# A change to a kernel

A Trainium2 kernel in Tile. Each change is traced through the code before it is run; then its result is given, and at the end why.

## The inputs

From the reference program:

~~~python
kernel_name = 'mk_conv_preact_d2_conv_nchw32_f4a4f8'
def setup_inputs(seed: int = 0):
    np.random.seed(seed)
    _w = jnp.asarray
    def _rec_inputs():
        import jax
        import jax.numpy as jnp
        _gk = jax.random.key(seed)
        x = 0.007807 + 0.1251 * jax.random.normal(jax.random.fold_in(_gk, 1), (32, 32, 128, 128), jnp.float32)
        return x
    x = _rec_inputs()
    def _L0_conv_setup():
        import jax, jax.numpy as jnp
        import numpy as np
        NUM_ITER = 5
        B_S, C, N_C = (32, 32, 128)
        key = jax.random.key(seed)
        X = jax.random.normal(key, (B_S, C, N_C, N_C), dtype=jnp.float32)
        A = jnp.einsum('bcij,bckj->bcik', X, X) / N_C
        A = A + 0.001 * jnp.eye(N_C, dtype=jnp.float32)
        return {'A': A}
    _L0_conv_all = _L0_conv_setup()
    _L0_conv_in = {k: v for k, v in _L0_conv_all.items() if k in ()}
    del _L0_conv_all
    def _L1_conv_setup():
        import jax, jax.numpy as jnp
        import numpy as np
        M1 = 32
        M2 = 32
        key = jax.random.key(seed)
        k1, k2, k3 = jax.random.split(key, 3)
        in_ch, out_ch = (32, 32)
        scale = 1.0 / (in_ch * out_ch)
        x = jax.random.normal(k1, (8, in_ch, 256, 256), dtype=jnp.float32)
        weights1 = scale * jax.random.uniform(k2, (in_ch, out_ch, M1, M2), dtype=jnp.float32)
        weights2 = scale * jax.random.uniform(k3, (in_ch, out_ch, M1, M2), dtype=jnp.float32)
        return {'x': x, 'weights1': weights1, 'weights2': weights2}
    _L1_conv_all = _L1_conv_setup()
    _L1_conv_in = {k: v for k, v in _L1_conv_all.items() if k in ('weights1', 'weights2', )}
    del _L1_conv_all
    return {
        "x": x,
        "L1_conv_weights1": _L1_conv_in["weights1"],
        "L1_conv_weights2": _L1_conv_in["weights2"],
    }
~~~

## The kernel

This version passes the check below. Lines that stand in the diff are not repeated here, as marked.

~~~python
from contextlib import ExitStack
import concourse.bass as bass
import concourse.tile as tile
from concourse import mybir
from concourse.masks import make_identity
from concourse._compat import with_exitstack
F32 = mybir.dt.float32
AF = mybir.ActivationFunctionType
ALU = mybir.AluOpType
AX = mybir.AxisListType
PSUM = bass.MemoryType.PSUM
DRAM = bass.MemoryType.DRAM
P = 128
B = 32
# ... lines 15 to 362 stand in the diff
    n = np.arange(P)
# ... lines 364 to 390 stand in the diff
~~~

## The check

Each version is built for the chip and then run in the instruction-level simulator with its race detector on. The run must end, and the outputs must be finite and agree with the reference within bounds. A version can fail by a data race, a semaphore race, a deadlock, NaN or inf, wrong values, a read of memory that it has not written, or a refusal by the build. The simulator fills memory that was never written with NaN and refuses most reads of bytes that still belong to an earlier tile. Tile gives a tile its slot at its first write; tiles of one tag take their slots in the order in which the code first writes them, while other ready work may be reordered; a deadlock over slots is found when the kernel is built.

## Change 1, to the kernel above

~~~diff
--- before.py
+++ after.py
@@ -15,348 +15,462 @@
 C = 32
 G = 16
 LANES = 4
-NSTEPS = 5
+GROUPS = (26, 6)
+QA = 3 + 12 ** (1 / 3)
+QR = 2 * QA - 9
+QD = 39 / QA
 EPS = 1e-5
-KIN = 16
+K = 64
+KK = 16
 L = 32
-T_FH = slice(0, 128)
-T_FW = slice(128, 192)
-T_IW = slice(192, 448)
-T_IH = slice(448, 576)
+T_FW = slice(0, 64)
+T_FH = slice(64, 192)
+T_IH = slice(192, 448)
+T_IW = slice(448, 576)
 T_COLS = 576
 @with_exitstack
 def conv_preact_kernel(
     ctx: ExitStack,
     tc: tile.TileContext,
     x: bass.AP,
-    w1: bass.AP,
-    w2: bass.AP,
+    xt_in: bass.AP,
+    wk: bass.AP,
     table: bass.AP,
     out: bass.AP,
 ):
     nc = tc.nc
     const = ctx.enter_context(tc.tile_pool(name="const", bufs=1))
     dram = ctx.enter_context(tc.tile_pool(name="dram", bufs=1, space=DRAM))
-    spec = ctx.enter_context(tc.tile_pool(name="spec", bufs=1))
     tab = const.tile([P, T_COLS], F32, name="tab")
     nc.sync.dma_start(out=tab, in_=table)
     ident = const.tile([P, P], F32, name="ident")
     make_identity(nc, ident)
-    eye15 = const.tile([P, 4, P], F32, name="eye15")
-    for j in range(4):
-        nc.vector.tensor_scalar_mul(eye15[:, j, :], ident, 1.5)
+    eyes = {}
+    for name, f in (("eye15", 1.5), ("eye_d", QD), ("eye_q", 36 / 16)):
+        eyes[name] = const.tile([P, 4, P], F32, name=name)
+        for j in range(4):
+            nc.vector.tensor_scalar_mul(eyes[name][:, j, :], ident, f)
     avg_mean = const.tile([P, P], F32, name="avg_mean")
     nc.vector.memset(avg_mean, -1.0 / 512)
     avg_q = const.tile([P, P], F32, name="avg_q")
     nc.vector.memset(avg_q, 1.0 / (P * P))
+    avg_v = const.tile([P, 1], F32, name="avg_v")
+    nc.vector.memset(avg_v, 0.5 / (P * P))
+    avg_0 = const.tile([P, 1], F32, name="avg_0")
+    nc.vector.memset(avg_0, -P * P / 512)
     mid = [dram.tile([P, C, P], F32, name=f"mid{b}", tag=f"mid{b}") for b in range(B)]
-    xs = spec.tile([P, KIN, L, B], F32, name="xs")
-    with ExitStack() as phase:
-        xp = phase.enter_context(tc.tile_pool(name="xp", bufs=3))
-        up = phase.enter_context(tc.tile_pool(name="up", bufs=1))
-        nsp = phase.enter_context(tc.tile_pool(name="nsp", bufs=8))
-        small = phase.enter_context(tc.tile_pool(name="small", bufs=2))
-        ps_ns = phase.enter_context(tc.tile_pool(name="ps_ns", bufs=5, space=PSUM))
-        ps_ax = phase.enter_context(tc.tile_pool(name="ps_ax", bufs=2, space=PSUM))
-        ps_st = phase.enter_context(tc.tile_pool(name="ps_st", bufs=1, space=PSUM))
-        def root(v, n, tag, f=1.0):
-            s0 = small.tile([P, n], F32, tag=f"{tag}_s0", name=f"{tag}_s0")
-            nc.scalar.activation(s0, v, AF.Sqrt, scale=1.0 / (f * f))
-            q = small.tile([P, n], F32, tag=f"{tag}_q", name=f"{tag}_q")
-            nc.vector.reciprocal(q, s0)
-            nc.vector.tensor_mul(q, q, v)
-            nc.vector.scalar_tensor_tensor(q, q, 1.0 / (f * f), s0, ALU.mult, ALU.add)
-            s = small.tile([P, n], F32, tag=f"{tag}_s", name=f"{tag}_s")
-            nc.vector.tensor_scalar_mul(s, q, 0.5 * f)
-            return s
-        def stats(st, tag):
-            f = st.rearrange("p (g c) (e t) -> p g (c e) t", c=2, t=3)
-            ms = small.tile([P, G], F32, tag=f"{tag}_ms", name=f"{tag}_ms")
-            nc.vector.tensor_reduce(ms, f[:, :, :, 1], AX.X, ALU.add)
-            pm = ps_st.tile([P, 64], F32, tag="st", name=f"{tag}_pm")
-            nc.tensor.matmul(pm[:, 0:G], avg_mean, ms, start=True, stop=True)
-            nm = small.tile([P, G], F32, tag=f"{tag}_nm", name=f"{tag}_nm")
-            nc.vector.tensor_copy(nm, pm[:, 0:G])
-            d = small.tile([P, G, 4], F32, tag=f"{tag}_d", name=f"{tag}_d")
-            nc.vector.tensor_tensor(
-                d, f[:, :, :, 1], nm[:, :, None].to_broadcast([P, G, 4]), ALU.add
-            )
-            nc.vector.tensor_mul(d, d, d)
-            nc.vector.scalar_tensor_tensor(
-                d, d, 64.0, f[:, :, :, 2], ALU.mult, ALU.add
-            )
-            q = small.tile([P, C], F32, tag=f"{tag}_qs", name=f"{tag}_qs")
-            nc.vector.tensor_reduce(
-                q, d.rearrange("p g (c e) -> p (g c) e", e=2), AX.X, ALU.add
-            )
-            pq = ps_st.tile([P, 64], F32, tag="st", name=f"{tag}_pq")
-            nc.tensor.matmul(pq[:, 0:C], avg_q, q, start=True, stop=True)
-            return nm, pq[:, 0:C]
-        def prep(b, made):
-            xt = xp.tile([P, C, P], F32, tag="xt", name=f"xt{b}")
-            for i in range(4):
-                nc.sync.dma_start(
-                    out=xt[:, 8 * i : 8 * i + 8, :],
-                    in_=x[b, 8 * i : 8 * i + 8].rearrange("c h w -> h c w"),
-                )
-            yield
-            st = small.tile([P, C, 6], F32, tag="a_st", name=f"a_st{b}")
-            for c in range(C):
-                nc.vector.bn_stats(st[:, c, :], xt[:, c, :])
-                if c % 8 == 7:
+    xs = [dram.tile([KK, P, n, 32], F32, name=f"xs{i}", tag=f"xs{i}") for i, n in enumerate(GROUPS)]
+    od = [
+        dram.tile([n, 2, K, 16, L], F32, name=f"od{i}", tag=f"od{i}") for i, n in enumerate(GROUPS)
+    ]
+    where = [(i, b) for i, n in enumerate(GROUPS) for b in range(n)]
+    sets = ctx.enter_context(tc.tile_pool(name="sets", bufs=1))
+    stp = ctx.enter_context(tc.tile_pool(name="stp", bufs=2))
+    up = ctx.enter_context(tc.tile_pool(name="up", bufs=1))
+    sp = ctx.enter_context(tc.tile_pool(name="sp", bufs=2))
+    small = ctx.enter_context(tc.tile_pool(name="small", bufs=2))
+    modes = ctx.enter_context(tc.tile_pool(name="modes", bufs=1))
+    inv = ctx.enter_context(tc.tile_pool(name="inv", bufs=1))
+    ps_ns = ctx.enter_context(tc.tile_pool(name="ps_ns", bufs=5, space=PSUM))
+    ps_ax = ctx.enter_context(tc.tile_pool(name="ps_ax", bufs=3, space=PSUM))
+    wts = [modes.tile([P, 4, 4, 4, C], F32, name=f"wt{i}") for i in range(3)]
+    xks = [modes.tile([P, B, 32], F32, name=f"xk{i}") for i in range(2)]
+    for t in wts + xks:
+        nc.gpsimd.memset(t, 0.0)
+    def bank(pool=None):
+        if pool is None:
+            pool = ps_ax
+        return pool.tile([P, 4, P], F32, tag="ps", name="ps")
+    def root(v, n, tag, f=1.0):
+        s0 = small.tile([P, n], F32, tag=f"{tag}_s0", name=f"{tag}_s0")
+        nc.scalar.activation(s0, v, AF.Sqrt, scale=1.0 / (f * f))
+        q = small.tile([P, n], F32, tag=f"{tag}_q", name=f"{tag}_q")
+        nc.vector.reciprocal(q, s0)
+        nc.vector.tensor_mul(q, q, v)
+        nc.vector.scalar_tensor_tensor(q, q, 1.0 / (f * f), s0, ALU.mult, ALU.add)
+        s = small.tile([P, n], F32, tag=f"{tag}_s", name=f"{tag}_s")
+        nc.vector.tensor_scalar_mul(s, q, 0.5 * f)
+        return s
+    def moments(st, tag):
+        f = st.rearrange("p (g c) (e t) -> p g (c e) t", c=2, t=3)
+        ms = small.tile([P, G], F32, tag=f"{tag}_ms", name=f"{tag}_ms")
+        nc.vector.tensor_reduce(ms, f[:, :, :, 1], AX.X, ALU.add)
+        pm = bank()[:, 0, 0:G]
+        nc.tensor.matmul(pm, avg_mean, ms, start=True, stop=True)
+        nm = small.tile([P, G], F32, tag=f"{tag}_nm", name=f"{tag}_nm")
+        nc.vector.tensor_copy(nm, pm)
+        d = small.tile([P, G, 4], F32, tag=f"{tag}_d", name=f"{tag}_d")
+        nc.vector.tensor_tensor(
+            d, f[:, :, :, 1], nm[:, :, None].to_broadcast([P, G, 4]), ALU.add
+        )
+        nc.vector.tensor_mul(d, d, d)
+        nc.vector.scalar_tensor_tensor(d, d, 64.0, f[:, :, :, 2], ALU.mult, ALU.add)
+        return ms, nm, d
+    def prep(b, made):
+        st = small.tile([P, C, 6], F32, tag="a_st", name=f"a_st{b}")
+        tiles = []
+        def load(i):
+            t = stp.tile([P, 8, P], F32, tag="xs", name=f"xs{b}_{i}")
+            nc.sync.dma_start(out=t, in_=xt_in[b, :, 8 * i : 8 * i + 8, :])
+            tiles.append(t)
+        load(0)
+        yield
+        for i in range(4):
+            if i < 3:
+                load(i + 1)
+            for c in range(8):
+                nc.vector.bn_stats(st[:, 8 * i + c, :], tiles[i][:, c, :])
+                if c % 4 == 3:
                     yield
-            nm, pq = stats(st, "a")
-            yield
-            v = small.tile([P, C + G], F32, tag="a_v", name=f"a_v{b}")
-            nc.vector.tensor_copy(v[:, 0:C], pq)
-            vg = small.tile([P, G], F32, tag="a_vg", name=f"a_vg{b}")
-            nc.vector.tensor_reduce(
-                vg, v[:, 0:C].rearrange("p (g c) -> p g c", c=2), AX.X, ALU.add
-            )
-            nc.vector.tensor_scalar(v[:, C:], vg, 0.5, EPS, ALU.mult, ALU.add)
-            s = root(v, C + G, "a_r")
-            inv = small.tile([P, C + G], F32, tag="a_inv", name=f"a_inv{b}")
-            nc.vector.reciprocal(inv, s)
-            yield
-            sc = small.tile([P, C], F32, tag="a_sc", name=f"a_sc{b}")
-            nc.vector.tensor_scalar_mul(sc, inv[:, 0:C], 1.0 / P)
-            n = small.tile([P, G, 2], F32, tag="a_n", name=f"a_n{b}")
-            nc.vector.tensor_tensor(
-                n,
-                s[:, 0:C].rearrange("p (g c) -> p g c", c=2),
-                inv[:, C:, None].to_broadcast([P, G, 2]),
+        _, nm, d = moments(st, "a")
+        q = small.tile([P, C], F32, tag="a_qs", name=f"a_qs{b}")
+        nc.vector.tensor_reduce(
+            q, d.rearrange("p g (c e) -> p (g c) e", e=2), AX.X, ALU.add
+        )
+        pq = bank()[:, 0, 0:C]
+        nc.tensor.matmul(pq, avg_q, q, start=True, stop=True)
+        v = small.tile([P, C + G], F32, tag="a_v", name=f"a_v{b}")
+        nc.vector.tensor_copy(v[:, 0:C], pq)
+        yield
+        vg = small.tile([P, G], F32, tag="a_vg", name=f"a_vg{b}")
+        nc.vector.tensor_reduce(
+            vg, v[:, 0:C].rearrange("p (g c) -> p g c", c=2), AX.X, ALU.add
+        )
+        nc.vector.tensor_scalar(v[:, C:], vg, 0.5, EPS, ALU.mult, ALU.add)
+        s = root(v, C + G, "a_r")
+        inv = small.tile([P, C + G], F32, tag="a_inv", name=f"a_inv{b}")
+        nc.vector.reciprocal(inv, s)
+        yield
+        sc = small.tile([P, C], F32, tag="a_sc", name=f"a_sc{b}")
+        nc.vector.tensor_scalar_mul(sc, inv[:, 0:C], 1.0 / P)
+        n = small.tile([P, G, 2], F32, tag="a_n", name=f"a_n{b}")
+        nc.vector.tensor_tensor(
+            n,
+            s[:, 0:C].rearrange("p (g c) -> p g c", c=2),
+            inv[:, C:, None].to_broadcast([P, G, 2]),
+            ALU.mult,
+        )
+        nn = small.tile([P, C], F32, tag="a_nn", name=f"a_nn{b}")
+        nc.vector.tensor_scalar_mul(nn, n.rearrange("p g c -> p (g c)"), float(P))
+        sn = root(nn, C, "a_t")
+        scr = small.tile([P, C], F32, tag="a_scr", name=f"a_scr{b}")
+        nc.vector.tensor_scalar_mul(scr, sc, QR)
+        off = small.tile([P, G, 2], F32, tag="a_off", name=f"a_off{b}")
+        nc.vector.tensor_tensor(
+            off,
+            scr.rearrange("p (g c) -> p g c", c=2),
+            nm[:, :, None].to_broadcast([P, G, 2]),
+            ALU.mult,
+        )
+        made[b] = (nm, sc, sn, scr, off.rearrange("p g c -> p (g c)"))
+        yield
+    def four(tag, bufs):
+        return sets.tile([P, 4, P], F32, tag=tag, name=tag, bufs=bufs)
+    def taken(ps, tag, bufs=4, f=1.0):
+        t = four(tag, bufs)
+        if f == 1.0:
+            nc.scalar.copy(t, ps)
+        else:
+            nc.scalar.mul(t, ps, f)
+        return t
+    def plus(ps, f, t, tag, bufs=4):
+        s = four(tag, bufs)
+        nc.vector.scalar_tensor_tensor(s, ps, f, t, ALU.mult, ALU.add)
+        return s
+    def products(lhsT, rhs):
+        ps = bank(ps_ns)
+        for j in range(4):
+            nc.tensor.matmul(ps[:, j, :], lhsT[:, j, :], rhs[:, j, :], start=True, stop=True)
+        return ps
+    def transposed(t, pool=None):
+        ps = bank(pool)
+        for j in range(4):
+            nc.tensor.transpose(ps[:, j, :], t[:, j, :], ident)
+        return ps
+    raw = {}
+    def fetch(b, g):
+        xt, t = four("xt", 11), four("b", 7)
+        nc.sync.dma_start(out=xt, in_=xt_in[b, :, 4 * g : 4 * g + 4, :])
+        nc.sync.dma_start(out=t, in_=x[b, 4 * g : 4 * g + 4].rearrange("c h w -> h c w"))
+        raw[b, g] = xt, t
+    def staged(b, g, nm, sc, sn, scr, off):
+        chans = range(4 * g, 4 * g + 4)
+        m = four("x", 6)
+        xt, mb = raw.pop((b, g))
+        for j, c in enumerate(chans):
+            nc.gpsimd.tensor_scalar(
+                m[:, j, :],
+                xt[:, j, :],
+                nm[:, c // 2 : c // 2 + 1],
+                sc[:, c : c + 1],
+                ALU.add,
                 ALU.mult,
             )
-            nn = small.tile([P, C], F32, tag="a_nn", name=f"a_nn{b}")
-            nc.vector.tensor_scalar_mul(nn, n.rearrange("p g c -> p (g c)"), float(P))
-            sn = root(nn, C, "a_t")
-            made[b] = (xt, nm, sc, sn)
+            nc.scalar.activation(
+                mb[:, j, :],
+                mb[:, j, :],
+                AF.Identity,
+                bias=off[:, c : c + 1],
+                scale=scr[:, c : c + 1],
+            )
+        r = four("r", 6)
+        nc.gpsimd.tensor_tensor(r, mb, eyes["eye_d"], ALU.add)
+        return xt, m, mb, r
+    def quartic(m, mb, r):
+        v = plus(products(mb, m), -1 / (QA * QR), m, "v")
+        yield
+        w = plus(transposed(v, ps_ns), -QA, r, "w", 3)
+        yield
+        q = plus(products(v, w), -QA / 16, eyes["eye_q"], "q")
+        yield
+        return q
+    def newton(g, sn, xt, m, mb, r):
+        q = yield from quartic(m, mb, r)
+        y = taken(products(q, m), "y")
+        yield
+        m = taken(products(q, y), "m")
+        yield
+        mb = taken(transposed(m, ps_ns), "mb", 3, QR)
+        r = four("r", 6)
+        nc.gpsimd.tensor_tensor(r, mb, eyes["eye_d"], ALU.add)
+        yield
+        q = yield from quartic(m, mb, r)
+        pw, py = products(q, m), products(q, y)
+        w, y = taken(pw, "t"), taken(py, "y4", 3)
+        yield
+        t = plus(products(w, q), -0.5, eyes["eye15"], "t")
+        yield
+        ps = products(t, y)
+        for j in range(4):
+            c = 4 * g + j
+            nc.vector.scalar_tensor_tensor(
+                xt[:, j, :], ps[:, j, :], sn[:, c : c + 1], xt[:, j, :], ALU.mult, ALU.add
+            )
+        yield
+    def forward(b, q, u, st, pair):
+        ps = bank()
+        for i, xt in enumerate(pair):
+            nc.tensor.matmul(ps[64 * i : 64 * i + 64], tab[:, T_FW], xt, start=True, stop=True)
+        sw = four("sw", 2)
+        nc.scalar.copy(sw, ps)
+        for i, xt in enumerate(pair):
+            nc.sync.dma_start(out=mid[b][:, 8 * q + 4 * i : 8 * q + 4 * i + 4, :], in_=xt)
+        yield
+        ps = transposed(sw)
+        for i in range(2):
+            c = 8 * q + 4 * i
+            nc.scalar.copy(
+                u[:, :, :, c : c + 4].rearrange("h s l c -> h (s l) c"),
+                ps[:, :, 64 * i : 64 * i + 64].rearrange("h c m -> h m c"),
+            )
+        yield
+        for i, xt in enumerate(pair):
+            for j in range(4):
+                nc.vector.bn_stats(st[:, 8 * q + 4 * i + j, :], xt[:, j, :])
             yield
-        def bank(pool, tag):
-            return pool.tile([P, 4, P], F32, tag=tag, name=tag)
-        def three_less(ps, tag, bufs):
-            t = nsp.tile([P, 4, P], F32, tag=tag, name=tag, bufs=bufs)
-            nc.vector.scalar_tensor_tensor(t, ps, -0.5, eye15, ALU.mult, ALU.add)
-            return t
-        def taken(ps, tag, bufs):
-            t = nsp.tile([P, 4, P], F32, tag=tag, name=tag, bufs=bufs)
-            nc.scalar.copy(t, ps)
-            return t
-        def products(lhsT, rhs):
-            ps = bank(ps_ns, "ns")
+    def spectrum(b, u, st):
+        uv = u.rearrange("h s (t e l) c -> h s e t (l c)", e=2, l=4)
+        ps = bank()
+        for s in range(2):
+            for e in range(2):
+                nc.tensor.matmul(
+                    ps[64 * e : 64 * e + 64],
+                    tab[:, T_FH.start + s * K : T_FH.start + (s + 1) * K],
+                    uv[:, s, e],
+                    start=(s == 0),
+                    stop=(s == 1),
+                )
+        z = four("sw", 2)
+        nc.scalar.copy(z, ps)
+        yield
+        ms, _, d = moments(st, "b")
+        yield
+        q = small.tile([P, G], F32, tag="b_qs", name=f"b_qs{b}")
+        nc.vector.tensor_reduce(q, d, AX.X, ALU.add)
+        qr = small.tile([P, 4, G, 2], F32, tag="b_qr", name=f"b_qr{b}")
+        nc.vector.tensor_copy(qr, q[:, None, :, None].to_broadcast([P, 4, G, 2]))
+        mr = small.tile([P, G, 2], F32, tag="b_mr", name=f"b_mr{b}")
+        nc.vector.tensor_copy(mr, ms[:, :, None].to_broadcast([P, G, 2]))
+        pv = bank()[:, 0, :]
+        nc.tensor.matmul(
+            pv[:, 0:1], qr.rearrange("p l g c -> p (l g c)"), avg_v, start=True, stop=True
+        )
+        nc.tensor.matmul(
+            pv[0:C, 1:2], mr.rearrange("p g c -> p (g c)"), avg_0, start=True, stop=True
+        )
+        v = small.tile([P, 2], F32, tag="b_v", name=f"b_v{b}")
+        nc.vector.tensor_scalar(v[:, 0:1], pv[:, 0:1], 1.0, EPS, ALU.mult, ALU.add)
+        nc.vector.tensor_copy(v[0:C, 1:2], pv[0:C, 1:2])
+        yield
+        s = root(v[:, 0:1], 1, "b_r", 256.0)
+        r = small.tile([P, 1], F32, tag="b_inv", name=f"b_inv{b}")
+        nc.vector.reciprocal(r, s)
+        yield
+        ps = transposed(z)
+        spec = sp.tile([P, KK, 4, 8], F32, tag="spec", name=f"spec{b}")
+        nc.scalar.activation(
+            spec.rearrange("p k q t -> p t q k"),
+            ps.rearrange("p t (e q k) -> p (t e) q k", e=2, q=4),
+            AF.Identity,
+            scale=r,
+        )
+        nc.vector.scalar_tensor_tensor(
+            spec[0:C, 0, 0, 0:1], v[0:C, 1:2], r[0:C], spec[0:C, 0, 0, 0:1], ALU.mult, ALU.add
+        )
+        yield
+        i, j = where[b]
+        nc.sync.dma_start(
+            out=xs[i][:, :, j, :].rearrange("k p m -> p k m"),
+            in_=spec.rearrange("p k q t -> p k (q t)"),
+        )
+        yield
+    def mode_products(i):
+        n = GROUPS[i]
+        def load(step):
+            kk, h = divmod(step, 2)
+            wt = wts[step % 3]
+            for l4 in range(4):
+                rows = slice(32 * l4, 32 * l4 + 32)
+                nc.sync.dma_start(out=wt[rows, l4], in_=wk[kk, h, rows])
+            if not h:
+                nc.sync.dma_start(out=xks[kk % 2][:, 0:n, :], in_=xs[i][kk])
+        load(0)
+        load(1)
+        for step in range(2 * KK):
+            yield
+            kk, h = divmod(step, 2)
+            wt, xk = wts[step % 3], xks[kk % 2]
+            if step + 2 < 2 * KK:
+                load(step + 2)
+            if not h:
+                om = modes.tile([P, C, L], F32, tag="om", name=f"om{i}_{kk}", bufs=2)
+            pm = bank()
+            for t in range(4):
+                for q in range(4):
+                    nc.tensor.matmul(
+                        pm[32 * q : 32 * q + 32, t, :],
+                        xk[:, :, 8 * q + 4 * h + t],
+                        wt[:, :, q, t, :],
+                        start=True,
+                        stop=True,
+                    )
+            src = pm.rearrange("p t (l o) -> p o (t l)", l=4)
+            dst = om[:, :, 16 * h : 16 * h + 16]
+            nc.scalar.copy(dst, src)
+            if h:
+                yield
+                for q in range(4):
+                    nc.sync.dma_start(
+                        out=od[i][:, :, KK * q + kk],
+                        in_=om[32 * q : 32 * q + n].rearrange("b (e o) l -> b e o l", e=2),
+                    )
+        yield
+    def inverse(b):
+        g, n = where[b]
+        ob = inv.tile([P, 16, L], F32, tag="ob", name=f"ob{b}", bufs=2)
+        nc.sync.dma_start(out=ob, in_=od[g][n].rearrange("e k o l -> (e k) o l"))
+        yield
+        for d in range(2):
+            pg = [bank() for _ in range(2)]
             for j in range(4):
-                nc.tensor.matmul(
-                    ps[:, j, :], lhsT[:, j, :], rhs[:, j, :], start=True, stop=True
-                )
-            return ps
-        def transposed(t):
-            ps = bank(ps_ns, "ns")
-            for j in range(4):
-                nc.tensor.transpose(ps[:, j, :], t[:, j, :], ident)
-            return ps
-        def newton(g, xt, nm, sc, sn):
-            chans = range(4 * g, 4 * g + 4)
-            y = nsp.tile([P, 4, P], F32, tag="y", name="y0")
-            for j, c in enumerate(chans):
-                nc.gpsimd.tensor_scalar(
-                    y[:, j, :],
-                    xt[:, c, :],
-                    nm[:, c // 2 : c // 2 + 1],
-                    sc[:, c : c + 1],
-                    ALU.add,
-                    ALU.mult,
-                )
-            yield
-            zt = three_less(transposed(y), "zt", 8)
-            yield
-            y = taken(products(zt, y), "y", 8)
-            yield
-            for _ in range(NSTEPS - 2):
-                t = three_less(products(zt, y), "t", 5)
-                yield
-                tt = taken(transposed(t), "tt", 5)
-                yield
-                py, pz = products(tt, y), products(t, zt)
-                y, zt = taken(py, "y", 8), taken(pz, "zt", 8)
-                yield
-            tt = three_less(products(y, zt), "tt", 5)
-            yield
-            ps = products(tt, y)
-            for j, c in enumerate(chans):
-                nc.vector.scalar_tensor_tensor(
-                    xt[:, c, :], ps[:, j, :], sn[:, c : c + 1], xt[:, c, :], ALU.mult, ALU.add
-                )
-            yield
-        def post(b, xt):
-            nc.sync.dma_start(out=mid[b], in_=xt)
-            st = small.tile([P, C, 6], F32, tag="b_st", name=f"b_st{b}")
-            for c in range(C):
-                nc.vector.bn_stats(st[:, c, :], xt[:, c, :])
-                if c % 8 == 7:
-                    yield
-            nm, pq = stats(st, "b")
-            yield
-            vg = small.tile([P, G], F32, tag="b_vg", name=f"b_vg{b}")
-            nc.vector.tensor_reduce(
-                vg, pq.rearrange("p (g c) -> p g c", c=2), AX.X, ALU.add
-            )
-            v = small.tile([P, G], F32, tag="b_v", name=f"b_v{b}")
-            nc.vector.tensor_scalar(v, vg, 0.5, EPS, ALU.mult, ALU.add)
-            s = root(v, G, "b_r", 256.0)
-            r = small.tile([P, G], F32, tag="b_inv", name=f"b_inv{b}")
-            nc.vector.reciprocal(r, s)
-            yield
-            u = up.tile([P, P, C], F32, tag="u", name=f"u{b}")
-            for q in range(C // 4):
-                xn = nsp.tile([P, 4, P], F32, tag="xn", name=f"xn{b}_{q}", bufs=2)
                 for i in range(2):
-                    g = 2 * q + i
-                    nc.gpsimd.tensor_scalar(
-                        xn[:, 2 * i : 2 * i + 2, :],
-                        xt[:, 2 * g : 2 * g + 2, :],
-                        nm[:, g : g + 1],
-                        r[:, g : g + 1],
-                        ALU.add,
-                        ALU.mult,
-                    )
-                yield
-                ps = bank(ps_ax, "ax")
-                for j in range(4):
-                    nc.tensor.matmul(
-                        ps[:, j, :], xn[:, j, :], tab[:, T_FH], start=True, stop=True
-                    )
-                nc.scalar.copy(u[:, :, 4 * q : 4 * q + 4], ps.rearrange("w c m -> w m c"))
-            yield
-            uv = u.rearrange("w (s k r) c -> w s k (r c)", s=2, r=4)
-            ps = ps_ax.tile([P, KIN, L], F32, tag="ax", name=f"f{b}")
-            for kin in range(KIN):
-                for s in range(2):
-                    nc.tensor.matmul(
-                        ps[:, kin, :],
-                        uv[:, s, kin, :],
-                        tab[:, T_FW.start + s * L : T_FW.start + (s + 1) * L],
-                        start=(s == 0),
-                        stop=(s == 1),
-                    )
-                if kin % 4 == 3:
-                    yield
-            nc.vector.tensor_copy(xs[:, :, :, b], ps)
-            yield
-        made = {}
-        back = []
-        for _ in prep(0, made):
-            pass
-        lanes = [None] * LANES
-        left = [C // 4] * B
-        todo = [(b, g) for b in range(B) for g in range(C // 4)]
-        rounds = 0
-        while todo or any(lanes) or back:
-            for i in range(LANES):
-                if lanes[i] is None and todo and rounds >= 3 * i:
-                    b, g = todo.pop(0)
-                    if g == 0:
-                        while b not in made:
-                            if next(back[0], back) is back:
-                                back.pop(0)
-                        if b + 1 < B:
-                            back.append(prep(b + 1, made))
-                    lanes[i] = (b, newton(g, *made[b]))
-                if lanes[i] is not None:
-                    b, steps = lanes[i]
-                    if next(steps, lanes) is lanes:
-                        lanes[i] = None
-                        left[b] -= 1
-                        if not left[b]:
-                            back.append(post(b, made[b][0]))
-            rounds += 1
-            if back and next(back[0], back) is back:
-                back.pop(0)
-    opool = ctx.enter_context(tc.tile_pool(name="opool", bufs=1))
-    ot = opool.tile([P, 8, 4 * KIN, B], F32, name="ot")
-    with ExitStack() as phase:
-        wp = phase.enter_context(tc.tile_pool(name="wp", bufs=2))
-        mp = phase.enter_context(tc.tile_pool(name="mp", bufs=2))
-        ps_m = phase.enter_context(tc.tile_pool(name="ps_m", bufs=1, space=PSUM))
-        ps_t = phase.enter_context(tc.tile_pool(name="ps_t", bufs=3, space=PSUM))
-        for kq in range(4):
-            wt = wp.tile([P, C, 4, L], F32, tag="wt", name=f"wt{kq}")
-            for r in range(4):
-                src = (w1, w2)[r // 2]
-                k0 = (r % 2) * KIN + 4 * kq
-                nc.sync.dma_start(
-                    out=wt[32 * r : 32 * r + 32], in_=src[:, :, k0 : k0 + 4, :]
-                )
-            om = mp.tile([P, 4, 8, 4, L], F32, tag="om", name=f"om{kq}")
-            for lh in range(2):
-                pm = [
-                    ps_m.tile([P, 16, C], F32, tag=f"pm{r}", name=f"pm{kq}_{lh}_{r}")
-                    for r in range(4)
-                ]
-                for k4 in range(4):
-                    for l in range(16):
-                        for r in range(4):
+                    for s in range(2):
+                        for e in range(2):
+                            col = 64 * i + 32 * s
+                            rows = slice(64 * e, 64 * e + 64)
                             nc.tensor.matmul(
-                                pm[r][32 * k4 : 32 * k4 + 32, l, :],
-                                xs[32 * r : 32 * r + 32, 4 * kq + k4, 16 * lh + l, :],
-                                wt[32 * r : 32 * r + 32, :, k4, 16 * lh + l],
+                                pg[e][col : col + 32, j, :],
+                                ob[rows, 8 * d + 4 * i + j, :],
+                                tab[rows, T_IH.start + s * P : T_IH.start + (s + 1) * P],
                                 start=True,
                                 stop=True,
                             )
-                for r in range(4):
-                    src = pm[r].rearrange("p l (o4 og) -> p og o4 l", o4=4)
-                    dst = om[:, r, :, :, 16 * lh : 16 * lh + 16]
-                    if r % 2:
-                        nc.vector.tensor_copy(dst, src)
-                    else:
-                        nc.scalar.copy(dst, src)
-            for r in range(4):
-                omr = om[:, r].rearrange("p og o4 l -> p og (o4 l)")
-                for h in range(2):
-                    pt = ps_t.tile([P, 4, 4, B], F32, tag="pt", name=f"pt{kq}_{r}_{h}")
-                    for i in range(4):
-                        nc.tensor.transpose(pt[:, i].rearrange("p k b -> p (k b)"), omr[:, 4 * h + i, :], ident)
-                    k0 = KIN * r + 4 * kq
-                    dst = ot[:, 4 * h : 4 * h + 4, k0 : k0 + 4, :]
-                    if h:
-                        nc.vector.tensor_copy(dst, pt)
-                    else:
-                        nc.scalar.copy(dst, pt)
-    with ExitStack() as phase:
-        gp = phase.enter_context(tc.tile_pool(name="gp", bufs=8))
-        yp = phase.enter_context(tc.tile_pool(name="yp", bufs=3))
-        ps_g = phase.enter_context(tc.tile_pool(name="ps_g", bufs=1, space=PSUM))
-        ps_y = phase.enter_context(tc.tile_pool(name="ps_y", bufs=4, space=PSUM))
+            gts, yts = [], []
+            for e in range(2):
+                gts.append(inv.tile([P, 4, P], F32, tag="gt", name=f"gt{b}_{d}_{e}", bufs=3))
+                nc.scalar.copy(gts[e], pg[e])
+                yts.append(inv.tile([P, 8, P], F32, tag="yt", name=f"yt{b}_{d}_{e}", bufs=5))
+                o = 16 * e + 8 * d
+                nc.sync.dma_start(out=yts[e], in_=mid[b][:, o : o + 8, :])
+            yield
+            for e in range(2):
+                py = [bank() for _ in range(2)]
+                for i in range(2):
+                    rows = slice(64 * i, 64 * i + 64)
+                    nc.tensor.matmul(
+                        py[i], tab[rows, T_IW], gts[e][rows], start=True, stop=True
+                    )
+                for i in range(2):
+                    y = yts[e][:, 4 * i : 4 * i + 4, :]
+                    nc.vector.tensor_add(y, py[i], y)
+                yield
+                o = 16 * e + 8 * d
+                nc.sync.dma_start(out=out[b, :, o : o + 8, :], in_=yts[e])
+    made = {}
+    preps = []
+    posts = []
+    backs = []
+    def step(queue):
+        if queue and next(queue[0], queue) is queue:
+            queue.pop(0)
+    lanes = [None] * LANES
+    todo = [(b, g) for b in range(B) for g in range(C // 4)]
+    fetches = list(todo)
+    stages = list(todo)
+    ready = []
+    ended = {}
+    def stage():
+        b, g = stages.pop(0)
+        if g == 0:
+            while b not in made:
+                step(preps)
+            if b + 1 < B:
+                preps.append(prep(b + 1, made))
+        ready.append(staged(b, g, *made[b]))
+        if fetches:
+            fetch(*fetches.pop(0))
+    def end(b, g, xt):
+        if g == 0:
+            u = up.tile([P, 2, L, C], F32, tag="u", name=f"u{b}")
+            st = small.tile([P, C, 6], F32, tag="b_st", name=f"b_st{b}")
+            ended[b] = (u, st, [])
+        u, st, done = ended[b]
+        done.append(xt)
+        if g % 2:
+            posts.append(forward(b, g // 2, u, st, done[-2:]))
+        if g == C // 4 - 1:
+            posts.append(spectrum(b, u, st))
+            i, n = where[b]
+            if n == GROUPS[i] - 1:
+                posts.append(follow(i))
+    def follow(i):
+        backs.append(mode_products(i))
         for b in range(B):
-            xt = yp.tile([P, C, P], F32, tag="xt", name=f"yt{b}")
-            nc.sync.dma_start(out=xt, in_=mid[b])
-            for h in range(2):
-                pg = [
-                    ps_g.tile([P, 4, P], F32, tag=f"pg{q}", name=f"pg{b}_{h}_{q}")
-                    for q in range(4)
-                ]
-                for i in range(4):
-                    for s in range(2):
-                        for o4 in range(4):
-                            rows = slice(32 * o4, 32 * o4 + 32)
-                            nc.tensor.matmul(
-                                pg[o4][64 * s : 64 * s + 64, i, :],
-                                ot[rows, 4 * h + i, :, b],
-                                tab[rows, T_IW.start + s * P : T_IW.start + (s + 1) * P],
-                                start=True,
-                                stop=True,
-                            )
-                for o4 in range(4):
-                    gt = gp.tile([P, 4, P], F32, tag="gt", name=f"gt{b}_{h}_{o4}")
-                    nc.scalar.copy(gt, pg[o4])
-                    py = ps_y.tile([P, 4, P], F32, tag="py", name=f"py{b}_{h}_{o4}")
-                    nc.tensor.matmul(py, tab[:, T_IH], gt, start=True, stop=True)
-                    o = 8 * o4 + 4 * h
-                    nc.vector.tensor_add(xt[:, o : o + 4, :], py, xt[:, o : o + 4, :])
-            for i in range(2):
-                nc.scalar.dma_start(
-                    out=out[b, 16 * i : 16 * i + 16].rearrange("c h w -> h c w"),
-                    in_=xt[:, 16 * i : 16 * i + 16, :],
-                )
+            if where[b][0] == i:
+                backs.append(inverse(b))
+        yield
+    preps.append(prep(0, made))
+    for _ in range(2):
+        fetch(*fetches.pop(0))
+    stage()
+    for _ in range(3):
+        fetch(*fetches.pop(0))
+    rounds = 0
+    while todo or any(lanes) or posts or backs:
+        for i in range(LANES):
+            if lanes[i] is None and todo and rounds >= 3 * i:
+                b, g = todo.pop(0)
+                xt = ready[0][0]
+                lanes[i] = (b, g, xt, newton(g, made[b][2], *ready.pop(0)))
+                if stages:
+                    stage()
+            if lanes[i] is not None:
+                b, g, xt, steps = lanes[i]
+                if next(steps, lanes) is lanes:
+                    lanes[i] = None
+                    end(b, g, xt)
+            step((backs, preps, backs, posts)[i])
+        rounds += 1
 def _table():
     import numpy as np
     k = np.concatenate([np.arange(32), np.arange(96, 128)])
@@ -364,27 +478,33 @@
     row = 2 * np.pi * (np.outer(n, k) % P) / P
     col = 2 * np.pi * (np.outer(n, np.arange(L)) % P) / P
     t = np.zeros((P, T_COLS))
-    rows = np.stack([np.cos(row), np.sin(row)]).reshape(2, P, 4, KIN)
-    t[:, T_FH] = rows.transpose(1, 0, 3, 2).reshape(P, P)
-    t[:, T_IH] = rows.transpose(0, 2, 3, 1).reshape(P, P)
-    t[:, T_FW] = np.concatenate([np.cos(col), -np.sin(col)], 1)
-    t[:, T_IW] = np.tile(np.concatenate([np.cos(col).T, -np.sin(col).T], 1) / (P * P), (4, 1))
+    t[:, T_FW] = np.concatenate([np.cos(col), np.sin(col)], 1)
+    t[:, T_FH] = np.concatenate([np.cos(row), -np.sin(row)], 1)
+    t[:, T_IH] = np.tile(np.concatenate([np.cos(row).T, np.sin(row).T], 1), (2, 1))
+    t[:, T_IW] = np.tile(np.concatenate([np.cos(col).T, -np.sin(col).T], 0) / (P * P), (2, 1))
     return t.astype(np.float32)
-_INS = ["x", "L1_conv_weights1", "L1_conv_weights2"]
-_OUT = (B, C, P, P)
+_OUT = (B, P, C, P)
 def kernel(**inputs):
     import numpy as np
     import concourse.bacc as bacc
     from concourse.bass_utils import run_bass_kernel_spmd
     nc = bacc.Bacc("TRN2", target_bir_lowering=False, num_devices=1)
-    arrays = {f"in_{n}": np.ascontiguousarray(inputs[n]) for n in _INS}
-    arrays["in_table"] = _table()
-    args = [
-        nc.dram_tensor(n, a.shape, mybir.dt.from_np(a.dtype), kind="ExternalInput").ap()
+    x = np.ascontiguousarray(inputs["x"])
+    w = np.stack([np.asarray(inputs[f"L1_conv_weights{i}"]) for i in (1, 2)])
+    w = w.reshape(2, C, C, 2, KK, 2, 4, 4).transpose(4, 5, 7, 1, 0, 3, 6, 2)
+    arrays = {
+        "in_x": x,
+        "in_xt": np.ascontiguousarray(x.transpose(0, 3, 1, 2)),
+        "in_wk": np.ascontiguousarray(w).reshape(KK, 2, P, 4, 4, C),
+        "in_table": _table(),
+    }
+    aps = {
+        n: nc.dram_tensor(n, a.shape, mybir.dt.from_np(a.dtype), kind="ExternalInput").ap()
         for n, a in arrays.items()
-    ]
+    }
+    args = [aps[f"in_{n}"] for n in ("x", "xt", "wk", "table")]
     args.append(nc.dram_tensor("out", _OUT, F32, kind="ExternalOutput").ap())
     with tile.TileContext(nc) as tc:
         conv_preact_kernel(tc, *args)
     r = run_bass_kernel_spmd(nc, [arrays], core_ids=[0])
-    return r.results[0]["out"]
+    return np.ascontiguousarray(r.results[0]["out"].transpose(0, 2, 3, 1))
~~~

### Trace

1. Diff, in order.
- Constants: `NSTEPS`, `KIN` go; `GROUPS = (26, 6)`, `QA/QR/QD`, `K`, `KK` arrive; the table columns are redivided, still 576 wide.
- Const pool: `eye15` becomes three eyes; `avg_v`, `avg_0` are added.
- DRAM tiles `xs0/xs1`, `od0/od1` replace the SBUF tiles `xs` and `ot`.
- All phase `ExitStack`s go. Pools `sets`, `stp`, `up`, `sp`, `small`, `modes`, `inv`, `ps_ns` (5) and `ps_ax` (3) are entered on the kernel's `ctx`.
- `prep` loads through `stp`; `staged`, `quartic`, `newton` run on `four(...)` tiles with a bufs count per tag.
- `forward`/`spectrum` write `u`, `spec`, `xs`; `mode_products` uses `wts`, `xks`, `om`; `inverse` uses `ob`, `gt`, `yt`.
- The driver gets queues `preps`, `posts`, `backs`; the host transposes x, the weights and the output.

2. PSUM space. Tag `ps` is `[P, 4, P]` F32, 4*128*4 = 2048 bytes, one bank. `ps_ns` has 5 and `ps_ax` 3, so 8 banks of 8. That fits exactly, with no other PSUM pool.

3. SBUF lifetime. Formerly `xp`, `nsp`, `wp`, `gp`, `yp` belonged to one `phase` each and their space returned between phases. Now every pool is `ctx.enter_context(...)`, so all of them are live together until the kernel ends. Does the sum fit? It is formed in bytes per partition.

4. Pool `const`: `tab` 576*4 = 2304; `ident` 512; three eyes at 2048 = 6144; `avg_mean` and `avg_q` 1024; `avg_v` and `avg_0` 4 bytes each before padding. About 9992.

5. Pool `sets`, each slot 2048. Counts from the calls:
- `four("xt", 11), four("b", 7)`: 18.
- `four("x", 6)` and `four("r", 6)`: 12, making 30.
- `"v"` default 4, `"w", 3`, `"q"` default 4: 41.
- `"y"` 4, `"m"` 4, `"mb", 3`: 52.
- `"t"` 4 (shared by `w` and `t` in `newton`), `"y4", 3`: 59.
- `four("sw", 2)`: 61.
61*2048 = 124928.

6. Pools `stp`, `up`, `sp`: `[P, 8, P]` is 4096, twice, 8192. `u` is `[P, 2, L, C]` = 2*32*32*4 = 8192, once. `spec` is `[P, KK, 4, 8]` = 16*4*8*4 = 2048, twice, 4096. Together 20480.

7. Pool `small`, per buffer. For the `a_` tags: `a_st` 768, `a_ms` 64, `a_nm` 64, `a_d` 256, `a_qs` 128, `a_v` 192, `a_vg` 64, three `a_r` 576, `a_inv` 192, `a_sc`/`a_n`/`a_nn` 384, three `a_t` 384, `a_scr`/`a_off` 256: 3328. For `b_`: `b_st` 768, `b_ms`/`b_nm` 128, `b_d` 256, `b_qs` 64, `b_qr` 4*32*4 = 512, `b_mr` 128, and a few of 4 to 8 bytes, 24 in all: 1880. Twice 5208 is 10416.

8. Pool `modes`: `wt` is `[P, 4, 4, 4, C]` = 64*32*4 = 8192, three of them, 24576. `xk` is `[P, B, 32]` = 4096, two, 8192. `om` is `[P, C, L]` = 4096, `bufs=2`, 8192. Together 40960.

9. Pool `inv`: `ob` `[P, 16, L]` 2048 by 2 = 4096; `gt` 2048 by 3 = 6144; `yt` `[P, 8, P]` 4096 by 5 = 20480. Together 30720.

10. Total: 9992 + 124928 = 134920; + 20480 = 155400; + 10416 = 165816; + 40960 = 206776; + 30720 = 237496 bytes, before padding. The Trainium skill's page "SBUF — State Buffer" gives 224 KiB (229376) physical and about 208 KiB (212992) usable per partition on trn2. The total is over the usable size by 24504 bytes and over the physical size by 8120. Padding only adds.

11. Could the same counting method condemn the passing kernel? Its first phase: `const` 2304 + 512 + 2048 + 1024 = 5888; `xs` 16*32*32*4 = 65536; `xp` 3*16384 = 49152; `up` 16384; `nsp` y 8, zt 8, t 5, tt 5, xn 2 = 28 slots, 57344; `small` under 10 KiB. About 194304 plus that, below 212992. The method agrees with a kernel that passes.

12. Could tag sharing shrink the new sum? The lists give `name=f"wt{i}"` and `name=f"xk{i}"` but no `tag`, and the eyes give `name=name`. If each of these sets shared one slot, 16384 + 4096 + 4096 = 24576 bytes would go, leaving 212920 before padding: practically the whole usable size even then. But three simultaneously live weight tiles, all memset before use, cannot share one slot at `bufs=1`, so that reading, if it fitted, would stop the build by a slot cycle instead. The separate names point to separate slots, and the overflow stands.

13. Remaining places, briefly. Are the off-diagonal `wt` bytes written before the matmul reads them? `nc.gpsimd.memset(t, 0.0)` covers `wts` and `xks` whole, and the loads write only `wt[rows, l4]`. Columns 26 to 31 of `xk` stay zero in group 0; in group 1 columns 6 to 25 hold old finite data whose output rows `om[32 * q : 32 * q + n]` never exports.

14. Do row tiles collide in a PSUM bank? In `inverse`, `e` selects rows 0 or 64 and also `pg[e]`, separate banks; `py[i]` likewise has one bank per row half. In `mode_products` all outputs use K = 128, and each `q` has its own 32-partition quadrant. In `spectrum`, the two `e` groups write quadrants 0-1 and 2-3, and `start` clears only the quadrants written.

15. Operand legality: GpSimd in `staged` reads `xt`, `mb`, eyes and small scalars, all SBUF. PSUM is evacuated by `nc.scalar` and `nc.vector` with one PSUM tensor each. `v[C:, 1:2]` is never written, and the reads stop at `v[0:C, 1:2]`.

16. Forecast. The SBUF demand of pools held open together, at least 237496 bytes per partition, is beyond even the physical 229376. That holds on every schedule and comes before any simulation. A slot deadlock among the `four` tags would be secondary. The build is expected to refuse the kernel for lack of space.

Verdict before the run: the build refuses it (chance of passing: 6 in 100).

### Result

The version was refused by the build.

~~~text
ValueError: Not enough space for pool "inv" with 30 kb per partition, max_allocated=0 in MemoryType.SB. There was 5.59375 kb per partition left
  Pool allocated at kernel.py:73
  line 508, in kernel: conv_preact_kernel(tc, *args)
~~~

## Trying a fix

Steps 9 and 10 found this overflow. The message's 30 kb is step 9's 30720 bytes of `inv`, and its 5.59375 kb is 5728 bytes left by the earlier pools, so 24992 bytes are missing. A repair must free them without dropping any buffer below its simultaneously live tiles.

~~~diff
--- before.py
+++ after.py
@@ -74,5 +74,5 @@
     ps_ns = ctx.enter_context(tc.tile_pool(name="ps_ns", bufs=5, space=PSUM))
     ps_ax = ctx.enter_context(tc.tile_pool(name="ps_ax", bufs=3, space=PSUM))
-    wts = [modes.tile([P, 4, 4, 4, C], F32, name=f"wt{i}") for i in range(3)]
+    wts = [modes.tile([P, 4, 4, 4, C], F32, name=f"wt{i}") for i in range(2)]
     xks = [modes.tile([P, B, 32], F32, name=f"xk{i}") for i in range(2)]
     for t in wts + xks:
@@ -329,5 +329,5 @@
         def load(step):
             kk, h = divmod(step, 2)
-            wt = wts[step % 3]
+            wt = wts[step % 2]
             for l4 in range(4):
                 rows = slice(32 * l4, 32 * l4 + 32)
@@ -340,9 +340,7 @@
             yield
             kk, h = divmod(step, 2)
-            wt, xk = wts[step % 3], xks[kk % 2]
-            if step + 2 < 2 * KK:
-                load(step + 2)
+            wt, xk = wts[step % 2], xks[kk % 2]
             if not h:
-                om = modes.tile([P, C, L], F32, tag="om", name=f"om{i}_{kk}", bufs=2)
+                om = modes.tile([P, C, L], F32, tag="om", name=f"om{i}_{kk}", bufs=1)
             pm = bank()
             for t in range(4):
@@ -355,4 +353,6 @@
                         stop=True,
                     )
+            if step + 2 < 2 * KK:
+                load(step + 2)
             src = pm.rearrange("p t (l o) -> p o (t l)", l=4)
             dst = om[:, :, 16 * h : 16 * h + 16]
@@ -388,7 +388,7 @@
             gts, yts = [], []
             for e in range(2):
-                gts.append(inv.tile([P, 4, P], F32, tag="gt", name=f"gt{b}_{d}_{e}", bufs=3))
+                gts.append(inv.tile([P, 4, P], F32, tag="gt", name=f"gt{b}_{d}_{e}", bufs=2))
                 nc.scalar.copy(gts[e], pg[e])
-                yts.append(inv.tile([P, 8, P], F32, tag="yt", name=f"yt{b}_{d}_{e}", bufs=5))
+                yts.append(inv.tile([P, 8, P], F32, tag="yt", name=f"yt{b}_{d}_{e}", bufs=2))
                 o = 16 * e + 8 * d
                 nc.sync.dma_start(out=yts[e], in_=mid[b][:, o : o + 8, :])
~~~

`modes` shrinks by 12288 bytes, leaving 18016 for `inv`, which now needs 16384. Each `d` uses exactly two `gt` and two `yt`; `om` is exported before its successor is written. With two `wts`, `load(step + 2)` must follow the products reading that buffer, so it moves there. The risk is a slot cycle among the `four` tags, especially `xt` with 11, or wrong values that the refusal hid. Chance of passing: 77 in 100.

The patched version deadlocked.

~~~text
DeadlockException: Deadlock detected!
Tile xt_31352 (needed by I-31354, InstDMACopy from kernel.py::193) is waiting for a slot of tag 'xt' (without tag= or offset=, a tile's tag is its name) of pool 'sets' (bufs=11); all of that tag's slots are held by xt_29545, xt_29670, xt_29811, xt_29948, xt_30101, xt_30256, xt_30383, xt_30525, xt_30644, xt_30866, xt_31104.
Tile b_33026 (needed by I-33028, InstDMACopy from kernel.py::194) is waiting for a slot of tag 'b' (without tag= or offset=, a tile's tag is its name) of pool 'sets' (bufs=7); all of that tag's slots are held by b_31353, b_31602, b_31882, b_32112, b_32355, b_32544, b_32775.
Tile ob5_33961 (needed by I-33962, InstDMACopy from kernel.py::371) is waiting for a slot of tag 'ob' of pool 'inv' (bufs=2); all of that tag's slots are held by ob3_33367, ob4_33681.
[cut]
~~~

### A second try, on top of the first

The first overflow is gone; the slot deadlock that it hid now shows. In the cut message, `xt_31352` waits for `sets`, tag `xt`, with all 11 slots held. In `forward` the last `yield` stands inside `for i, xt`, so a pair takes five steps and an image's posts take 4*5 plus seven for `spectrum`, 27. `newton` takes 13 rounds, so eight groups on four lanes take 26, while `posts` advances once a round. The queue falls one round behind per image, delaying the release of finished `xt` tiles, until later lanes' tiles precede those releases in tag order. `b` and `ob` most likely wait behind this. The repair must make posts keep pace; one statistics step per pair gives 23 without touching slot counts.

~~~diff
--- before.py
+++ after.py
@@ -268,5 +268,5 @@
             for j in range(4):
                 nc.vector.bn_stats(st[:, 8 * q + 4 * i + j, :], xt[:, j, :])
-            yield
+        yield
     def spectrum(b, u, st):
         uv = u.rearrange("h s (t e l) c -> h s e t (l c)", e=2, l=4)
~~~

Posts now need 16 + 7 = 23 steps in 26 rounds, and the two of `follow` still fit. At staging, four lanes, one ready group and at most about five finished tiles need ten of the 11 `xt` slots; the five fetched ahead may wait. Each statistic is still written before `spectrum` reads it, and no space total changes. The remaining risk is another slot cycle in the cut message, or numerical error never yet reached. Chance of passing: 80 in 100.

The patched version passed the check.

The pass confirms that both faults are gone: SBUF fits with 1632 bytes more than needed, and the slots no longer deadlock, though the patched version was not run on a chip. The patch cures both for the check. It gives up the third `wt`, the second `om`, one `gt`, three `yt` and the separate statistics step of each `xt`. The second patch is a single hunk and was run alone on top of the first; no hunk of the first patch was run alone. That run ties the deadlock to the steps of `posts`, but the message is cut and does not print the full cycle, so the chain from the late releases to it, and that `b` and `ob` waited behind `xt`, stay inferences.

## Why change 1 failed

The rule is that pools open together must fit in one partition at once, as the build's message and the skill page's usable size have it. Before the change, closed phases protected the sum: `xp`, `up` and `nsp` returned their space before `wp`, `gp` and `yp` opened.

The second fault has its own rule. Tiles of one tag take their slots in code order, so the releases by queued generators must not fall further behind the new tiles than `bufs` and the other slots on the path allow. A queue that advances more slowly than the lanes fill it falls further behind with every image, and over enough images a fixed `bufs` can be too small. With `forward` at five steps, each of the 32 images adds a round of delay, and the two steps of `follow` add more. At four steps, three rounds per image are spare and the backlog does not build up.

On a chip. The build refuses this version, so no program exists and nothing reaches a chip.

The trace in hindsight. The forecast of a refusal was right. Steps 3 to 10 decided it: pools held open together, then added to 237496 bytes, 24504 over 212992. The build's shortfall is 24992; the 488 bytes between are 328 of padding, if small tiles round to 32 bytes, and 160 that the printed lines do not explain. The result bears out step 12's separate slots for `wt`, `xk` and the eyes: sharing would have left about 24 KiB more. Step 12's "would stop the build by a slot cycle" is a guess, not run. Steps 13 and 14 were not reached in this version, as the build stopped first; the patched version passes with the lines that steps 13 to 15 describe. A slot deadlock, which step 16 calls secondary, showed once the space sufficed. It showed in a version whose first patch had also cut the slots of `om`, `gt` and `yt`; the late `posts` stand in change 1 too, but no run shows that change 1 with its own slot counts would deadlock. The trace counted slots per tag, but not the steps of `posts` against the rounds of the lanes.

To carry over. When a change replaces pools scoped to phases by pools held open for the whole kernel, add up bufs times slot bytes over all SBUF pools, with per-call `bufs` overrides and separately named tiles, and compare with about 208 KiB per partition. Where queued generators release the tiles, count also their steps per image against the rounds per image.
